# A change to a kernel

A Trainium2 kernel in raw Bass. Each change is traced through the code before it is run; then its result is given, and at the end why.

## The inputs

From the reference program:

~~~python
kernel_name = 'mk_metaformer_d1_conv_nchw256_r4_6d8907'
~~~

The reference program's inputs, by name, type and shape:

~~~text
x: float32 [32, 64, 56, 56]
L0_conv_move1_bias: float32 [64]
L0_conv_w3: float32 [64, 64, 3, 3]
L0_conv_bn1_gamma: float32 [64]
L0_conv_bn1_beta: float32 [64]
L0_conv_bn1_mean: float32 [64]
L0_conv_bn1_var: float32 [64]
L0_conv_prelu1_move: float32 [64]
L0_conv_prelu1_slope: float32 [64]
L0_conv_prelu1_bias: float32 [64]
L0_conv_move2_bias: float32 [64]
L0_conv_w_pw: float32 [64, 64, 1, 1]
L0_conv_bn2_gamma: float32 [64]
L0_conv_bn2_beta: float32 [64]
L0_conv_bn2_mean: float32 [64]
L0_conv_bn2_var: float32 [64]
L0_conv_prelu2_move: float32 [64]
L0_conv_prelu2_slope: float32 [64]
L0_conv_prelu2_bias: float32 [64]
L0_ffn_gate_w: float32 [64, 8]
L0_ffn_gate_b: float32 [8]
L0_ffn_w1: float32 [8, 64, 256]
L0_ffn_b1: float32 [8, 256]
L0_ffn_w2: float32 [8, 256, 64]
L0_ffn_b2: float32 [8, 64]
~~~

## The kernel

This version passes the check below. Parts that the changes do not touch are left out, as marked.

~~~python
import concourse.bass as bass
from concourse import mybir
from contextlib import ExitStack
def metaformer_kernel(nc, x, move1, w3, g1, be1, mu1, va1, pm1, ps1, pb1, move2, w_pw,
                      g2, be2, mu2, va2, pm2, ps2, pb2, gate_w, gate_b, w1, b1, w2, b2, out):
    fp32, bf16 = mybir.dt.float32, mybir.dt.bfloat16
    i32, u32 = mybir.dt.int32, mybir.dt.uint32
    ALU, ACT, AX = mybir.AluOpType, mybir.ActivationFunctionType, mybir.AxisListType
    ds = bass.ds
    IMAGES, C, H, W = x.shape
    E, _, F = w1.shape
    HW = H * W
    PAIRS = IMAGES // 2
    P = 2 * C
    TOKENS = IMAGES * HW
    CAPACITY = -(-5 * TOKENS // (4 * E))
    CHUNK_ROWS = 8
    NCH = H // CHUNK_ROWS
    CW = CHUNK_ROWS * W
    TILES = -(-HW // P)
    LAST = HW - (TILES - 1) * P
    SLOTS = 2 * TILES
    assert 2 * LAST == P
    GROUP = 4
    RGROUP = 3
    NG = -(-TILES // RGROUP)
    ME = 2 * E
    GW = P + 2 * E
    HP, WP = H + 2, W + 2
    TAPS = 9
    XBUF, ZBUF = 4, 3
    GATE, TOKEN, KIND = C, C + 1, C + 2
    UNIT = C + 3
    PLACE = 4
    WIDE = 3 * C
    SUPER = 256
    SUB = SUPER // P
    TP = TOKENS // 2
    GROUPS = E * (E + 1) // 2
    group_at = [e * (2 * E + 1 - e) // 2 for e in range(E + 1)]
    NSUP = (TP + GROUPS * (SUPER - 1)) // SUPER
    BLOCKS0 = (HW + GROUPS * (SUPER - 1)) // SUPER
    BLOCKS1 = -(-HW // SUPER)
    BLOCKS = BLOCKS0 + BLOCKS1 * (PAIRS - 1)
    PACK = 1 << (HW + SUPER).bit_length()
    MID = 128
    assert NSUP - MID <= 256 and PACK * NSUP < 1 << 24
    HC = F // C
    KT = F // P
    WCOLS = F + 2 * KT * C + 2 * KT + 1
    W2_AT, B1_AT, B2_AT = F, F + 2 * KT * C, F + 2 * KT * C + 2 * KT
    RING = 8
    STRIDE = 12
    LOAD_AT, STORE_AFTER, ADD_AT, LAG = 63, 19, 62, 13
    GROUPS_AT = (5, 6, 7, 8, 9, 10, 11)
    SIDE = 2 * STRIDE
    ROUNDS = 7
    assert SIDE % RING == 0 and LOAD_AT >= LAG + BLOCKS0 - 1
    assert all(LOAD_AT + n * STRIDE - LAG >= (HW * (n + 1) + GROUPS * (SUPER - 1)) // SUPER - 1 for n in range(2 * ROUNDS + 1))
    assert LOAD_AT + ROUNDS * SIDE <= NSUP and ADD_AT + ROUNDS * SIDE < NSUP
    PIECES = (13, 12)
    assert sum(PIECES) == TILES and PIECES[0] * GROUPS + GROUPS <= 512
    FILL_ROW, OPEN_ROW = 32, 64
    KROWS = OPEN_ROW + 1
    piece_at = [sum(PIECES[:q]) for q in range(len(PIECES))]
    NPIECE = len(PIECES)
    EPS_C, EPS_T, EPS_BN = 1e-6, 1e-5, 1e-5
    LIMIT = 10000.0
# ... lines 69 to 73 left out
    NROWS = BLOCKS * SUPER
    SPARE = RING * SUB * P + 1
    rows = nc.dram_tensor("pairs_by_group", (PLACE * (NROWS + 1), UNIT), fp32).ap()
    row_pairs = rows[PLACE:, :].rearrange("(r u) w -> r (u w)", u=PLACE)[:, 0:2 * UNIT]
    done = nc.dram_tensor("results_by_pair", (PLACE * (SPARE + TP), C), fp32).ap()
    done_pairs = done[PLACE * SPARE:, :].rearrange("(t u) c -> t (u c)", u=PLACE)[:, 0:P]
    wtab = nc.dram_tensor("weights_by_group", (GROUPS, P, WCOLS), fp32).ap()
    x2d = nc.dram_tensor("block_output", (PAIRS, P, HW), fp32).ap()
    x_v = x.rearrange("(n i) c h w -> n (i c) (h w)", i=2)
    out_v = out.rearrange("(n i) c h w -> n (i c) (h w)", i=2)
    PJ = 28
    PP = HW // PJ
# ... lines 86 to 88 left out
    with ctx:
        def sb(name, shape, dt=fp32):
            return ctx.enter_context(nc.sbuf_tensor(name, shape, dt))
        def sem(name):
            return ctx.enter_context(nc.semaphore(name))
        taken = {}
        def part_of(t, p, *shape):
            n = 1
            for d in shape:
                n *= d
            at = taken.get(t.name, 0)
            taken[t.name] = at + n
            names = "abc"[:len(shape)]
            dims = {k: d for k, d in zip(names, shape)}
            return t[0:p, at:at + n].rearrange(f"p ({' '.join(names)}) -> p {' '.join(names)}", **dims)
        X = sb("X", [P, XBUF * HW])
        Z = sb("Z", [P, ZBUF * HW])
        S1 = sb("S1", [P, 2, HP, WP], bf16)
        X2 = sb("X2", [P, TILES * P])
        ROWS = sb("ROWS", [P, 2, TILES, 3 * UNIT])
        SQ = sb("SQ", [P, 2, CW])
# ... lines 110 to 117 left out
        SSQ = sb("SSQ", [P, 2, SLOTS])
        SQR = sb("SQR", [P, 2, RGROUP, P])
        LOGS = sb("LOGS", [P, 2, SLOTS, E])
# ... lines 121 to 159 left out
        WB = sb("WB", [P, TAPS + 1, P], bf16)
        W3 = part_of(X2, P, C * TAPS)
        ABSW = part_of(X2, P, C * TAPS)
        SW = part_of(X2, P, TAPS + 1, P)
        WPW = sb("WPW", [P, C])
        ABSP = sb("ABSP", [P, C])
        PARAMS = ("va1", "va2", "g1", "g2", "be1", "be2", "mu1", "mu2",
                  "pm1", "pm2", "pb1", "pb2", "ps1", "ps2", "move1", "move2")
        NPAR = len(PARAMS)
        PROWS = NPAR + E * HC + E
        prow = sb("prow", [PROWS, P])
        par = sb("par", [P, PROWS])
        cst = sb("cst", [P, 32])
        biasrow = sb("biasrow", [KROWS, RGROUP, GW], bf16)
        RT = part_of(X, P, RING, SUB, 2 * UNIT)
        RTH = RT.rearrange("p r j (h w) -> p r j h w", h=2)
        XT = part_of(X, P, 2, SUPER)
        HB = part_of(X, P, 2, HC, SUPER)
        WR = part_of(X, P, RING, WCOLS)
        YS = part_of(X, P, 2, SUPER)
        Y2 = part_of(N1S, P, SUB, P)
        SGN = part_of(N1S, P, SUB, P)
        PAIRNO = sb("PAIRNO", [P, RING, SUB], u32)
        SPARES = sb("SPARES", [P, RING, SUB])
        FINITE = part_of(N1S, P, SUB, P).bitcast(i32)
        RES = part_of(X, P, RING, SUB, WIDE)
        PAD = sb("PAD", [P, 2, UNIT])
        BB = sb("BB", [P, GROUPS, 2 * KT + 1])
        RX = ROWS[:].rearrange("p a k r -> p (a k r)")
        kinds = part_of(N2S, 1, NSUP)
        bank = [ctx.enter_context(nc.psum_tensor(f"bank{n}", [P, 512], fp32)) for n in range(8)]
        CEN, VARP, CONV, PW, SPREAD, PRE = bank[0], bank[1], bank[2:4], bank[4], bank[5], bank[7]
        second = [g > 0 and group_slot[g] == group_slot[g - 1] for g in range(NG)]
        ROWP = [PRE if second[g] else bank[6] for g in range(NG)]
# ... lines 194 to 249 left out
        s_x2s = [sem(f"block_stored_{j}") for j in range(NCH)]
# ... lines 251 to 255 left out
        s_rt = [sem(f"super_rows_loaded_{k}") for k in range(RING)]
# ... lines 257 to 267 left out
        s_g = sem("gating_step")
        s_res = sem("result_ready")
        s_wide = sem("result_widened")
        s_back = [sem(f"results_scattered_{k}") for k in range(RING)]
        s_rx = [sem("block_even_loaded"), sem("block_odd_loaded")]
        s_in3 = [sem("tokens_even_loaded"), sem("tokens_odd_loaded")]
# ... lines 274 to 278 left out
        FILLS = 26
        GATE_AT = 3 * P
        VAR_STEP = 3
        ROUTE_AT = (0, 0, 5, 7, 8, 11, 12, 14, 14, 14, 15, 17, 17, 18, 24, 24, 27, 31)
        SLICES = 5
        NROUTE = ROUTE_AT[-1]
        GSTEPS = 4
        def wait(eng, s, count):
            if isinstance(count, int) and count <= 0:
                return
            eng.wait_ge(s, count)
        def wait_apart(eng, s, count):
            wait(eng, s, count)
            if not isinstance(count, int):
                eng.sem_inc(s_past, 1)
        def super_tiles(eng, first, end, one):
            passes = (end - first) // RING
            if passes:
                with eng.Fori(0, passes) as n:
                    for u in range(RING):
                        one(n * RING + (first + u), (first + u) % RING)
            for k in range(first + passes * RING, end):
                one(k, k % RING)
        class Pair:
            def __init__(self, n, odd):
                self.n, self.odd = n, odd
            def x(self, c=0, width=HW):
                return ds((self.n % XBUF) * HW + c, width)
            def z(self, c=0, width=CW):
                return ds((self.n % ZBUF) * HW + c, width)
        def software_pipeline(eng, stage, constants=None):
            def run(i, odd):
                pick = lambda k: Pair(i + k, (odd + k) % 2)
                static = isinstance(i, int)
                ok = lambda k: not static or 0 <= i + k < PAIRS
                stage(*(pick(k) if ok(k) else None for k in (2, 1, 0, -1, -2)))
            run(-2, 0)
            if constants:
                eng.wait_ge(constants, 1)
            for i in range(-1, 4):
                run(i, i % 2)
            with eng.Fori(0, PAIRS // 2 - 3) as n:
                run(n * 2 + 4, 0)
                run(n * 2 + 5, 1)
            for i in range(PAIRS - 2, PAIRS + 1):
                run(i, i % 2)
        def hidden(q):
            return (bank[2][:, 0:SUPER], bank[3][:, 0:SUPER], bank[2][:, SUPER:2 * SUPER], bank[4][:, 0:SUPER])[q]
        def image_bank(odd, g):
            return bank[1] if (odd + g) % 2 == 0 else bank[6]
        def units(p):
            return ROWS[:, p.odd].rearrange("p k (u w) -> p k u w", w=UNIT)
        def T3(odd):
            w = PJ * P
            return Z[0:PP, odd * w:odd * w + w]
        def centered(c, alone):
            return SPREAD if alone and c % 2 else CEN
        WTAB_DMAS = E * (2 + 2 * KT) + 1
# ... lines 337 to 341 left out
        def _(pool):
            n = [0]
            def step(ins):
                n[0] += 1
                ins.then_inc(s_fill, 1)
            def fence():
                pool.wait_ge(s_fill, n[0])
# ... lines 349 to 389 left out
            for h in range(2):
                b = slice(h * C, h * C + C)
                first, last = biases[b, :, :, h], par[b, NPAR + E * HC:PROWS]
                for e in range(E):
                    g, m, k = slice(group_at[e], group_at[e + 1]), E - e, 3 * (h * E + e)
                    pool.tensor_copy(BB[b, g, 0:KT], first[:, e:e + 1, :].to_broadcast([C, m, KT])).then_inc(s_bb, 1)
                    pool.wait_ge(s_bb, k + 1)
                    pool.tensor_copy(BB[b, g, KT:2 * KT], first[:, e:E, :]).then_inc(s_bb, 1)
                    pool.wait_ge(s_bb, k + 2)
                    pool.tensor_copy(BB[b, g, 2 * KT], last[:, e:E] if h else last[:, e:e + 1].to_broadcast([C, m])).then_inc(s_bb, 1)
                    pool.wait_ge(s_bb, k + 3)
            def add_block(p, j):
                wait_apart(pool, s_q2, p.n * NCH + j + 1)
                wait_apart(pool, s_x2s[j], p.n * 16)
                old = next(g for g in range(NG) if last_chunk[g] >= j and (g + 1) * RGROUP * P >= (j + 1) * CW
                           or g == NG - 1)
                wait(pool, s_tr, (p.n - 1) * NG + old + 1)
                pool.tensor_tensor(X2[:, j * CW:(j + 1) * CW], Z[:, p.z(j * CW)], X[:, p.x(j * CW, CW)],
                                   ALU.add).then_inc(s_x2, 1)
            def scatter_tiles(p, first, end):
                for k in range(first, end):
                    m = P if k < TILES - 1 else LAST
                    pool.indirect_dma_start(
                        rows, bass.IndirectOffsetOnAxis(ap=idx[0:m, p.odd, k:k + 1], axis=0),
                        ROWS[0:m, p.odd, k, :], None).then_inc(s_sc[p.odd][k // RGROUP], 16)
            def one_pass(con, rou, sca):
                for c in range(NCH):
                    late, j = (con, c - 1) if c else (rou, NCH - 1)
                    if sca and c:
                        if c == 1:
                            wait_apart(pool, s_rr, sca.n + 1)
                            wait_apart(pool, s_rw, sca.n + 1)
                            wait_apart(pool, s_pad, sca.n * 16 + 16)
                        scatter_tiles(sca, (c - 1) * TILES // (NCH - 1), c * TILES // (NCH - 1))
                    if late:
                        add_block(late, j)
            def run(i, odd):
                pick = lambda k: Pair(i + k, (odd + k) % 2) if not isinstance(i, int) or 0 <= i + k < PAIRS else None
                one_pass(pick(0), pick(-1), pick(-2))
            for i in range(4):
                run(i, i % 2)
            with pool.Fori(0, PAIRS // 2 - 2) as n_i:
                run(n_i * 2 + 4, 0)
                run(n_i * 2 + 5, 1)
            for i in range(PAIRS, PAIRS + 2):
                run(i, i % 2)
            def scatter_super(k, u):
                wait_apart(pool, s_wide, k + 1)
                wait_apart(pool, s_pt, min(k + 6, NSUP) if isinstance(k, int) else k + 6)
                for j in range(SUB):
                    pool.indirect_dma_start(
                        done, bass.IndirectOffsetOnAxis(ap=PAIRNO[:, u, j:j + 1], axis=0),
                        RES[:, u, j, :], None,
                    ).then_inc(s_back[u], 16)
            super_tiles(pool, 0, NSUP, scatter_super)
        @block.sync
        def _(sp):
            def load(p):
                sp.dma_start(X[:, p.x()], x_v[ds(p.n, 1)].rearrange("a p m -> (a p) m")).then_inc(s_x[p.odd], 16)
            load(Pair(0, 0))
            for k, ap in enumerate((va1, va2, g1, g2, be1, be2, mu1, mu2)):
# ... lines 451 to 458 left out
            def load_block(q, odd):
                if isinstance(q, int) and q == 0:
                    for j in range(NCH):
                        sp.wait_ge(s_x2s[j], 16 * PAIRS)
                sp.dma_start(RX[:, odd * HW:odd * HW + HW], x2d[ds(q, 1)].rearrange("a p m -> (a p) m")).then_inc(s_rx[odd], 16)
            load(Pair(1, 1))
# ... lines 465 to 467 left out
            def clear_blocks(n):
                at, m = (n * BLOCKS1 + BLOCKS0 - BLOCKS1, BLOCKS1) if n else (0, BLOCKS0)
                wait(sp, s_pad, n * 16)
                sp.dma_start(row_pairs[at * SUPER:(at + m) * SUPER, :].rearrange("(b p) c -> p b c", p=P),
                             PAD[:].rearrange("p j c -> p (j c)").unsqueeze(1).to_broadcast([P, m * SUB, 2 * UNIT])
                             ).then_inc(s_pad, 16)
            def store_block(n, j):
                c = slice(j * CW, (j + 1) * CW)
                wait(sp, s_x2, n * NCH + j + 1)
                sp.dma_start(x2d[n, :, c], X2[:, c]).then_inc(s_x2s[j], 16)
            def group_weights(e):
                g, m = slice(group_at[e], group_at[e + 1]), E - e
                sp.dma_start(wtab[g, 0:C, 0:F], w1[e:e + 1].to_broadcast([m, C, F])).then_inc(s_wtab, 16)
                sp.dma_start(wtab[g, C:P, 0:F], w1[e:E]).then_inc(s_wtab, 16)
                for t in range(KT):
                    rest = w2[e:E, t * P:(t + 1) * P, :]
                    for h, part in ((0, rest[0:1].to_broadcast([m, P, C])), (1, rest)):
                        at = W2_AT + (h * KT + t) * C
                        sp.dma_start(wtab[g, :, at:at + C], part).then_inc(s_wtab, 16)
            sp.wait_ge(s_fill, FILLS)
            clear_blocks(0)
            for n in range(PAIRS):
                for j in range(NCH):
                    store_block(n, j)
                if n + XBUF < PAIRS:
                    load(Pair(n + XBUF, n % 2))
                if n + 1 < PAIRS:
                    clear_blocks(n + 1)
                if 1 <= n <= E:
# ... lines 497 to 501 left out
            for k in range(2):
                for g in range(NG):
                    sp.wait_ge(s_sc[k][g], 16 * scatters[g] * (PAIRS // 2))
            first_rows = row_pairs[0:NSUP * SUPER, :].rearrange("(b r) c -> r c b", r=SUPER)
            sp.dma_start(kinds[:, :], first_rows[0, KIND:KIND + 1, :], allow_slow_non_contiguous=True).then_inc(s_kind, 16)
            def load_rows(k, u):
                sp.dma_start(RT[:, u], row_pairs[ds(k * SUPER, SUPER), :].rearrange("(p j) c -> p j c", j=SUB)).then_inc(s_rt[u], 16)
            def load_weights(k, u):
                group = sp.value_load(kinds[0:1, ds(k, 1)].bitcast(i32), min_val=0, max_val=GROUPS - 1)
                sp.dma_start(WR[:, u], wtab[ds(group, 1)].rearrange("a p w -> (a p) w")).then_inc(s_rt[u], 16)
            def super_tile(k, u):
                wait_apart(sp, s_res, k - RING + 1)
                load_rows(k, u)
                load_weights(k, u)
            def results_back(q, odd):
                last = LOAD_AT - LAG + odd * STRIDE
                for u in range(RING):
                    wait_apart(sp, s_back[u], (q - odd) * (SIDE * 16 * SUB // RING // 2) + ((last - u) // RING + 1) * (16 * SUB))
            for u in range(RING):
                load_rows(u, u)
# ... lines 522 to 527 left out
            def load3(q, odd):
                results_back(q, odd)
                wait(sp, s_c3, NG3 * (q - 1))
                sp.dma_start(T3(odd).rearrange("p (j c) -> p j c", c=P), done_v[ds(q, 1)].rearrange("a p j c -> (a p) j c")).then_inc(s_in3[odd], 16)
            def reload(q, odd):
                wait(sp, s_out[odd], (q - odd) * 8)
                load_block(q, odd)
            def store3(q, odd):
                wait(sp, s_c3, NG3 * (q + 1))
                sp.dma_start(out_v[ds(q, 1)].rearrange("a p m -> (a p) m"),
                             RX[:, odd * HW:odd * HW + HW]).then_inc(s_out[odd], 16)
            def two_pairs(i, first=False):
                for r in range(SIDE):
                    k = LOAD_AT + r
                    super_tile(i * SIDE + k, k % RING)
                    for odd in range(2):
                        if r == odd * STRIDE:
                            load3(i * 2 + odd, odd)
                            if not first:
                                reload(i * 2 + odd, odd)
                        if (r - STORE_AFTER - odd * STRIDE) % SIDE == 0 and not (first and r < STORE_AFTER):
                            store3(i * 2 + odd if r >= STORE_AFTER + odd * STRIDE else i * 2 + odd - 2, odd)
            super_tiles(sp, RING, LOAD_AT, super_tile)
            two_pairs(0, True)
            with sp.Fori(0, ROUNDS - 1) as i_n:
                two_pairs(i_n + 1)
            q = 2 * ROUNDS
            super_tiles(sp, LOAD_AT + ROUNDS * SIDE, NSUP, super_tile)
            load3(q, 0)
            reload(q, 0)
            store3(q - 1, 1)
            for u in range(RING):
                sp.wait_ge(s_back[u], 16 * SUB * len(range(u, NSUP, RING)))
            load3(q + 1, 1)
            reload(q + 1, 1)
            store3(q, 0)
            store3(q + 1, 1)
            for k in range(2):
                sp.wait_ge(s_out[k], 16 * PAIRS // 2)
        @block.tensor
        def _(pe):
            mm = nc.tensor.matmul
            pe.wait_ge(s_fill, FILLS)
            def parameters():
                pe.wait_ge(s_setstep, 1)
                nc.tensor.transpose(PRE[0:P, 0:PROWS], prow[:, :], ident[0:PROWS, 0:PROWS]).then_inc(s_setp, 1)
            def sign_weights():
                pe.wait_ge(s_gate, 48)
                mm(PW[:, GATE_AT:GATE_AT + E], center[:, :], gw2[:, :], start=True, stop=True)
                pe.wait_ge(s_sgn, 4)
                for t0 in range(0, TAPS + 1, GROUP):
                    bk = (CONV[0], CONV[1], PW)[t0 // GROUP]
                    for t in range(t0, min(t0 + GROUP, TAPS + 1)):
                        last = nc.tensor.transpose(bk[:, (t - t0) * P:(t - t0 + 1) * P], SW[:, t, :], ident[:, :])
                    last.then_inc(s_setp, 1)
            def bias_row():
                pe.wait_ge(s_gw, 1)
                mm(PRE[0:KROWS, 0:GW], col(CB).to_broadcast([P, KROWS]), row_weights[:, :],
                   start=True, stop=True).then_inc(s_setp, 1)
            def center_chunk(cen, c, alone):
                wait(pe, s_sq, cen.n * NCH + c - alone)
                mm(centered(c, alone)[:, 0:CW], center[:, :], X[:, cen.x(c * CW, CW)],
                   start=True, stop=True).then_inc(s_cen, 1)
                if alone and c == 3:
                    parameters()
                if alone and c == 4:
                    sign_weights()
                if alone and c == NCH - 1:
                    bias_row()
            def group_piece(p, q):
                n, k0 = PIECES[q], piece_at[q]
                pe.wait_ge(s_t2c, p.n + 1)
                wait(pe, s_pv, p.n * NPIECE + q)
                if q == 0:
                    mm(PRE[:, SUM2:SUM2 + GROUPS], ones[0:TILES, :], tile_tot2[0:TILES, :], start=True, stop=True)
                mm(PRE[:, 0:n * GROUPS], upper[:, :], onegroup[:, k0:k0 + n, :].rearrange("p k g -> p (k g)"),
                   start=True, stop=False)
                for k in range(n):
                    last = mm(PRE[:, k * GROUPS:(k + 1) * GROUPS],
                              earlier2[:, k0 + k:k0 + k + 1].to_broadcast([KROWS, P]), tile_tot2[:, :],
                              start=False, stop=k == n - 1)
                last.then_inc(s_pq, 1)
            def one_pass(cen, nor, con, rou, old):
                alone = not (nor or con)
                for c in range(NCH):
# ... lines 613 to 629 left out
                    if norm:
                        if c == 1:
                            pe.wait_ge(s_r1, norm.n + 1)
                        wait(pe, s_xn, norm.n * NCH + jn)
                        mm(SPREAD[:, 0:CW], pick_bc[:, jn, :], RSTD1[:, :], start=True, stop=True).then_inc(s_bc, 1)
                    if late:
                        pe.wait_ge(s_s2, late.n * NCH + j + 1)
                        wait(pe, s_z2, late.n * NCH + j)
                        mm(PW[:, 0:CW], WB[:, TAPS, :], S2[:, (late.odd + j) % 2, :], start=True, stop=True).then_inc(s_pw, 1)
                    if for_rows:
                        for g in range(NG):
# ... lines 641 to 646 left out
                            else:
                                wait(pe, s_st, for_rows.n * NG + (before[-1] + 1 if before else 0))
                            if g == 0 and isinstance(for_rows.n, int) and for_rows.n == 0:
                                pe.wait_ge(s_br, 1)
# ... lines 651 to 658 left out
                    if rou and c == 5:
# ... lines 660 to 664 left out
                        last.then_inc(s_t2, 1)
                        mm(PRE[:, SUM0:SUM0 + E], ones[0:SLOTS, :], tile_tot[:, :], start=True, stop=True)
                        mm(PRE[:, 0:SLOTS * E], upper[:, :], onehot[:].rearrange("p s e -> p (s e)"),
                           start=True, stop=False)
                        by_expert = PRE[:, 0:SLOTS * E].rearrange("p (s e) -> p e s", e=E)
                        for e in range(E):
                            last = mm(by_expert[:, e, :], tile_tot[:, e:e + 1].to_broadcast([SLOTS, P]), earlier[:, :],
                                      start=False, stop=e == E - 1)
                        last.then_inc(s_pf, 1)
                    if cen:
# ... lines 675 to 681 left out
                    if rou and c == 4:
                        pe.wait_ge(s_oh, rou.n + 1)
                        for e in range(E):
                            last = mm(PRE[0:SLOTS, TOT0 + e:TOT0 + e + 1], onehot[:, :, e], ones[:, 0:1],
                                      start=True, stop=True)
                        last.then_inc(s_tt, 1)
                    if rou and c == 6:
                        group_piece(rou, 1)
            software_pipeline(pe, one_pass, s_const)
            PT, YT, YB = bank[0], bank[5], bank[7]
            def super_pass(k, ring, t=True, l1=True, l2=True, back=True):
                if t:
                    u = (ring + 1) % RING
                    wait(pe, s_rt[u], (k + 1 - u) * (32 // RING) + 32)
                    wait_apart(pe, s_xt, k + 1)
                    for d in range(SUB):
                        for h in range(2):
                            last = mm(PT[h * C:h * C + C, d * P:(d + 1) * P], RTH[:, u, d, h, 0:C], ident[:, :],
                                      start=True, stop=True)
                    last.then_inc(s_pt, 1)
                if l1:
                    wait(pe, s_xt, k + 1)
                    wait(pe, s_ha, k)
                    wait(pe, s_hb, k)
                    for q in range(HC):
                        b = slice(q % 2 * C, q % 2 * C + C)
                        mm(hidden(q), WR[b, ring, q // 2 * P:(q // 2 + 1) * P], XT[b, ring % 2, :],
                           start=True, stop=True).then_inc(s_h, 1)
                if l2:
                    b = (ring - 1) % RING
                    wait(pe, s_ha, k)
                    wait(pe, s_hb, k)
                    wait(pe, s_ys, k - 1)
                    for q in range(HC):
                        h = q % 2
                        at = W2_AT + (h * KT + q // 2) * C
                        last = mm(YT[h * C:h * C + C, 0:SUPER], WR[:, b, at:at + C], HB[:, b % 2, q, :],
                                  start=q < 2, stop=q >= HC - 2)
                    last.then_inc(s_y, 1)
                if back:
                    b = ring % 2
                    wait(pe, s_ys, k - 1)
                    wait_apart(pe, s_g, (k - 3) * GSTEPS + 1)
                    for d in range(SUB):
                        last = nc.tensor.transpose(YB[:, d * P:(d + 1) * P], YS[:, b, d * P:(d + 1) * P], ident[:, :])
                    last.then_inc(s_yb, 1)
            super_pass(-1, -1 % RING, l1=False, l2=False, back=False)
            super_pass(0, 0, l2=False, back=False)
            super_pass(1, 1, back=False)
            def image_group(q, odd, g):
                if g == 0:
                    wait(pe, s_in3[odd], (q - odd) * 8 + 16)
                wait(pe, s_c3, q * NG3 + g - 1)
                for j in range(GROUP):
                    t = (g * GROUP + j) * P
                    last = nc.tensor.transpose(image_bank(odd, g)[:, j * PP:(j + 1) * PP], T3(odd)[:, t:t + P], ident[0:PP, 0:PP])
                last.then_inc(s_t3, 1)
            super_pass(2, 2)
            super_tiles(pe, 3, ADD_AT, super_pass)
            def two_pairs(i):
                for r in range(SIDE):
                    k = ADD_AT + r
                    super_pass(i * SIDE + k, k % RING)
                    if r % STRIDE in GROUPS_AT:
                        image_group(i * 2 + r // STRIDE, r // STRIDE, GROUPS_AT.index(r % STRIDE))
            two_pairs(0)
            with pe.Fori(0, ROUNDS - 1) as i_n:
                two_pairs(i_n + 1)
            for k in range(ADD_AT + ROUNDS * SIDE, NSUP - 1):
                super_pass(k, k % RING)
            super_pass(NSUP - 1, (NSUP - 1) % RING, t=False)
            super_pass(NSUP, NSUP % RING, t=False, l1=False)
            super_pass(NSUP + 1, (NSUP + 1) % RING, t=False, l1=False, l2=False)
            for q in range(2 * ROUNDS, PAIRS):
                for g in range(NG3):
                    image_group(q, q % 2, g)
        @block.scalar
        def _(act):
            A = nc.scalar.activation
# ... lines 761 to 771 left out
            def one_pass(cen, nor, con, rou, old):
                for c in range(NCH):
                    late, j = (con, c - 1) if c else (rou, NCH - 1)
                    norm, jn = (nor, c - 1) if c else (con, NCH - 1)
                    for_rows, rows_slot = (con, c) if c >= 2 else (rou, c + NCH)
                    if nor and c == 0:
                        act.wait_ge(s_v1, nor.n + 1)
                        A(RA1[:, :], VAR1[:, :], ACT.Abs_reciprocal_sqrt).then_inc(s_sd1, 1)
                    if cen:
                        act.wait_ge(s_cen, cen.n * NCH + c + 1)
                        wait_apart(act, s_x2, (cen.n - ZBUF) * NCH + c + 1)
                        src = centered(c, not (nor or con))[:, 0:CW]
                        A(Z[:, cen.z(c * CW)], src, ACT.Copy).then_inc(s_xc, 1)
                        wait(act, s_vp, cen.n * NCH + c - 1)
                        A(SQ[:, (cen.odd + c) % 2, :], src, ACT.Square).then_inc(s_sq, 1)
# ... lines 787 to 813 left out
                    if rou and c == 6:
                        wait(act, s_sl, (rou.n + 1) * SLICES)
                        A(units(rou)[:, :, 2, 0:C], units(rou)[:, :, 0, 0:C], ACT.Copy).then_inc(s_rw, 1)
                    if for_rows:
                        r, odd = for_rows.n, for_rows.odd
                        for g in range(NG):
# ... lines 820 to 826 left out
                            A(LOGS[:, odd].rearrange("p (h k) e -> p k h e", h=2)[:, g * RGROUP:g * RGROUP + n],
                              src[:, :, P:GW].rearrange("p k (h e) -> p k h e", h=2), ACT.Copy)
                            wait(act, s_sc[odd][g], (r - odd) * 8 * scatters[g])
                            A(units(for_rows)[:, g * RGROUP:g * RGROUP + n, 0:2, 0:C],
                              src[:, :, 0:P].rearrange("p k (h c) -> p k h c", h=2), ACT.Copy)
                            wait(act, s_st, r * NG + g - 1)
                            for i in range(n):
                                for h in range(2):
                                    k = h * TILES + group_tiles[g][i]
                                    m = P if k % TILES < TILES - 1 else LAST
                                    last = A(SQR[0:m, (odd * NG + g) % 2, i, h * C:h * C + C], src[0:m, i, h * C:h * C + C], ACT.Square,
                                             accum_out=SSQ[0:m, odd, k:k + 1])
                            last.then_inc(s_st, 1)
            software_pipeline(act, one_pass, s_const)
            PT, YT = bank[0], bank[5]
            def super_pass(k, ring, t=True, h=True, y=True, wide=True):
                if t:
                    b = (ring + 1) % 2
                    wait(act, s_pt, k + 2)
                    wait(act, s_h, HC * k)
                    A(XT[:, b, :], PT[:, 0:SUPER], ACT.Copy).then_inc(s_xt, 1)
                if h:
                    wait(act, s_y, k - 1)
                    for q in (1, 0, 2):
                        wait(act, s_h, HC * k + (2 if q == 1 else HC - 1))
                        at = B1_AT + q % 2 * KT + q // 2
                        last = A(HB[:, ring % 2, q, :], hidden(q), ACT.Relu, bias=WR[:, ring, at:at + 1])
                    last.then_inc(s_ha, 1)
                if wide:
                    u = (ring - 3) % RING
                    wait_apart(act, s_res, k - 2)
                    A(RES[:, u, :, P:WIDE], RES[:, u, :, 0:C], ACT.Copy).then_inc(s_wide, 1)
                if y:
                    b = (ring - 1) % RING
                    wait(act, s_y, k)
                    wait_apart(act, s_yb, k - 2)
                    A(YS[:, b % 2, :], YT[:, 0:SUPER], ACT.Identity,
                      bias=WR[:, b, B2_AT:B2_AT + 1]).then_inc(s_ys, 1)
            super_pass(-1, -1 % RING, h=False, y=False, wide=False)
            super_pass(0, 0, y=False, wide=False)
            super_pass(1, 1, wide=False)
            super_pass(2, 2, wide=False)
            super_tiles(act, 3, NSUP - 1, super_pass)
            super_pass(NSUP - 1, (NSUP - 1) % RING, t=False)
            super_pass(NSUP, NSUP % RING, t=False, h=False)
            super_pass(NSUP + 1, (NSUP + 1) % RING, t=False, h=False, y=False)
            super_pass(NSUP + 2, (NSUP + 2) % RING, t=False, h=False, y=False)
        @block.vector
        def _(dve):
            V = nc.vector
            n = [0]
            def step(ins):
                n[0] += 1
                ins.then_inc(s_setstep, 1)
                dve.wait_ge(s_setstep, n[0])
            V.memset(SW[:], 0.0).then_inc(s_zero, 1)
            V.memset(S1[:].bitcast(u32), 0)
            V.memset(X2[:, HW:TILES * P], 0.0)
            V.memset(base[:], -1.0)
            V.memset(fill[:], float(SUPER))
# ... lines 887 to 931 left out
            def part16(t):
                return t[0:KROWS].rearrange("p a b -> p (a b)")[:, 0:GW]
# ... lines 934 to 947 left out
            def route(p, c):
                r = [ROUTE_AT[c]]
                def op(ins, s=None):
                    if s is not None:
                        ins.then_inc(s, 1)
                        return
                    r[0] += 1
                    ins.then_inc(s_route, 1)
                    wait(dve, s_route, p.n * NROUTE + r[0])
# ... lines 957 to 1011 left out
                def piece(q):
                    n, k = PIECES[q], slice(piece_at[q], piece_at[q] + PIECES[q])
                    dve.wait_ge(s_pq, p.n * NPIECE + q + 1)
                    op(V.tensor_tensor(rowsel2[:, 0:n, :], PRE[:, 0:n * GROUPS].rearrange("p (k g) -> p k g", g=GROUPS),
                                       onegroup[:, k, :], ALU.mult), s_pv)
                def piece_rows(q):
                    n, k = PIECES[q], slice(piece_at[q], piece_at[q] + PIECES[q])
                    dve.wait_ge(s_pv, p.n * NPIECE + q + 1)
                    op(V.tensor_reduce(rowid[:, k], rowsel2[:, 0:n, :], AX.X, ALU.add))
# ... lines 1021 to 1068 left out
            def scale_rows(p, i):
                k = slice(i * TILES // SLICES, (i + 1) * TILES // SLICES)
                n = k.stop - k.start
                both = units(p)[:, k, 0:2, 0:C]
                V.tensor_tensor(both, both, images(rst[:])[:, k].unsqueeze(3).to_broadcast([P, n, 2, C]),
                                ALU.mult).then_inc(s_sl, 1)
            def one_pass(cen, nor, con, rou, old):
                for c in range(NCH):
# ... lines 1077 to 1079 left out
                    if first:
                        wait(dve, s_vp, (nor.n + 1) * NCH)
                        V.tensor_scalar(VAR1[:, :], VARP[0:2 * NCH, 0:CW], EPS_C, None, ALU.add).then_inc(s_v1, 1)
                    if con:
                        dve.wait_ge(s_cv, con.n * NCH + c + 1)
# ... lines 1085 to 1106 left out
                    if con:
                        dve.wait_ge(s_n1, con.n * NCH + c + 1)
                        z = Z[:, con.z(c * CW)]
                        V.scalar_tensor_tensor(out=z, in0=N1[:, c % 2, :], scalar=col(OM1), in1=z,
                                               op0=ALU.mult, op1=ALU.add).then_inc(s_q1, 1)
                    if first:
                        wait(dve, s_nw, nor.n * 2 + 2)
                        wait(dve, s_bc, nor.n * NCH)
# ... lines 1115 to 1131 left out
                    if rou and c in (3, 4):
                        scale_rows(rou, 0 if c == 3 else 2)
                    if rou and c == 4:
                        scale_rows(rou, 3)
            software_pipeline(dve, one_pass)
            for c in (14, 15, 16):
                route(Pair(PAIRS - 1, (PAIRS - 1) % 2), c)
            YB = bank[7]
            def super_pass(k, ring, h=True, fin=True):
                if h:
                    wait(dve, s_h, HC * k + HC)
                    wait(dve, s_y, k - 1)
                    q = HC - 1
                    at = B1_AT + q % 2 * KT + q // 2
                    V.tensor_scalar(HB[:, ring % 2, q, :], hidden(q), WR[:, ring, at:at + 1],
                                    0.0, ALU.add, ALU.max).then_inc(s_hb, 1)
                if fin:
                    u = (ring - 2) % RING
                    g = [0]
                    def gstep(ins, wait=wait):
                        g[0] += 1
                        ins.then_inc(s_g, 1)
                        wait(dve, s_g, (k - 2) * GSTEPS + g[0])
                    wait_apart(dve, s_res, k - 2)
                    wait_apart(dve, s_back[u], (k - 2 - u) * (16 * SUB // RING))
                    wait(dve, s_yb, k - 1)
                    gstep(V.tensor_tensor(Y2[:].rearrange("p j (h c) -> p j h c", h=2),
                                          YB[:, 0:SUB * P].rearrange("p (j h c) -> p j h c", j=SUB, h=2),
                                          RTH[:, u, :, :, GATE:GATE + 1].to_broadcast([P, SUB, 2, C]), ALU.mult))
                    V.tensor_tensor(PAIRNO[:, u, :], RT[:, u, :, TOKEN], SPARES[:, u, :], ALU.max)
                    V.tensor_scalar(FINITE[:], Y2[:], 0.0, 0.0, ALU.mult, ALU.is_equal)
                    gstep(V.tensor_scalar(SGN[:], Y2[:], 0.0, None, ALU.is_gt))
                    gstep(V.scalar_tensor_tensor(out=SGN[:], in0=Y2[:], scalar=0.0, in1=SGN[:], op0=ALU.is_lt, op1=ALU.subtract))
                    gstep(V.tensor_scalar(RES[:, u, :, 0:P], SGN[:], -LIMIT, None, ALU.mult), wait_apart)
                    V.copy_predicated(RES[:, u, :, 0:P], FINITE[:], Y2[:]).then_inc(s_res, 1)
                    assert g[0] == GSTEPS
            def add_group(q, odd, g):
                if g == 0:
                    wait_apart(dve, s_rx[odd], (q - odd) * 8 + 16)
                wait(dve, s_t3, q * NG3 + g + 1)
                part = RX[:, odd * HW:odd * HW + HW].rearrange("p (t j) -> p j t", j=PJ)[:, g * GROUP:(g + 1) * GROUP, :]
                V.scalar_tensor_tensor(out=part, in0=image_bank(odd, g)[:, 0:GROUP * PP].rearrange("p (j t) -> p j t", t=PP),
                                       scalar=col(CB), in1=part, op0=ALU.add, op1=ALU.add).then_inc(s_c3, 1)
            super_pass(0, 0, fin=False)
            super_pass(1, 1, fin=False)
            super_pass(2, 2)
            super_tiles(dve, 3, ADD_AT, super_pass)
            with dve.Fori(0, ROUNDS) as i_n:
                for r in range(SIDE):
                    k = ADD_AT + r
                    super_pass(i_n * SIDE + k, k % RING)
                    if r % STRIDE in GROUPS_AT:
                        add_group(i_n * 2 + r // STRIDE, r // STRIDE, GROUPS_AT.index(r % STRIDE))
            for k in range(ADD_AT + ROUNDS * SIDE, NSUP + 2):
                super_pass(k, k % RING, h=k < NSUP)
            for q in range(2 * ROUNDS, PAIRS):
                for g in range(NG3):
                    add_group(q, q % 2, g)
_INS = ['x', 'L0_conv_move1_bias', 'L0_conv_w3', 'L0_conv_bn1_gamma', 'L0_conv_bn1_beta', 'L0_conv_bn1_mean',
        'L0_conv_bn1_var', 'L0_conv_prelu1_move', 'L0_conv_prelu1_slope', 'L0_conv_prelu1_bias', 'L0_conv_move2_bias',
        'L0_conv_w_pw', 'L0_conv_bn2_gamma', 'L0_conv_bn2_beta', 'L0_conv_bn2_mean', 'L0_conv_bn2_var',
        'L0_conv_prelu2_move', 'L0_conv_prelu2_slope', 'L0_conv_prelu2_bias', 'L0_ffn_gate_w', 'L0_ffn_gate_b',
        'L0_ffn_w1', 'L0_ffn_b1', 'L0_ffn_w2', 'L0_ffn_b2']
def kernel(**inputs):
# ... lines 1196 to 1198 left out
    from concourse.bass_utils import run_bass_kernel_spmd as _run
    nc = _bacc.Bacc("TRN2", target_bir_lowering=False, num_devices=1)
    arrays, args = {}, []
    for name in _INS:
        a = _np.ascontiguousarray(inputs[name])
        arrays[f"in_{name}_dram"] = a
        args.append(nc.dram_tensor(f"in_{name}_dram", a.shape, _mybir.dt.from_np(a.dtype), kind="ExternalInput").ap())
    shape = inputs['x'].shape
    args.append(nc.dram_tensor("out_0_dram", shape, _mybir.dt.float32, kind="ExternalOutput").ap())
# ... lines 1208 to 1211 left out
~~~

## The check

Each version is built for the chip and then run in the instruction-level simulator with its race detector on. The run must end, and the outputs must be finite and agree with the reference within bounds. A version can fail by a data race, a semaphore race, a deadlock, NaN or inf, wrong values, a read of memory that it has not written, or a refusal by the build. The simulator fills memory that was never written with NaN and refuses most reads of bytes that still belong to an earlier tile. The race detector takes semaphore waits and drains, with what follows from them, as order. Queue order serves between TensorE's matmuls and transposes, except in the row-tile case below; on another engine it does not order a compute instruction's write after an earlier compute instruction's read, whatever the distance. It also counts as data races, when nothing orders them, two engines on one PSUM bank and 32-partition quadrant, reads included; two matmuls from different row tiles of one tiling mode into one bank and quadrant; and two Pool instructions in which different Q7 cores both read or both write the same 16 partitions, the cores being counted from each operand's start partition. A wait on an engine's compute instruction covers its earlier compute instructions. Most reads of SBUF or PSUM bytes last written under another tensor's name are refused, padding included.

## Change 1, to the kernel above

~~~diff
--- before.py
+++ after.py
@@ -49,9 +49,9 @@
     KT = F // P
     WCOLS = F + 2 * KT * C + 2 * KT + 1
     W2_AT, B1_AT, B2_AT = F, F + 2 * KT * C, F + 2 * KT * C + 2 * KT
-    RING = 8
+    RING = 12
     STRIDE = 12
-    LOAD_AT, STORE_AFTER, ADD_AT, LAG = 63, 19, 62, 13
+    LOAD_AT, LOAD_FROM, STORE_AFTER, ADD_AT, LAG = 63, 4, 23, 62, 13
     GROUPS_AT = (5, 6, 7, 8, 9, 10, 11)
     SIDE = 2 * STRIDE
     ROUNDS = 7
@@ -172,6 +172,7 @@
         cst = sb("cst", [P, 32])
         biasrow = sb("biasrow", [KROWS, RGROUP, GW], bf16)
         RT = part_of(X, P, RING, SUB, 2 * UNIT)
+        S1F = S1[:].rearrange("p a h w -> p (a h w)").bitcast(fp32)
         RTH = RT.rearrange("p r j (h w) -> p r j h w", h=2)
         XT = part_of(X, P, 2, SUPER)
         HB = part_of(X, P, 2, HC, SUPER)
@@ -182,7 +183,8 @@
         PAIRNO = sb("PAIRNO", [P, RING, SUB], u32)
         SPARES = sb("SPARES", [P, RING, SUB])
         FINITE = part_of(N1S, P, SUB, P).bitcast(i32)
-        RES = part_of(X, P, RING, SUB, WIDE)
+        RES = [(X2[:] if u < 8 else S1F)[:, u % 8 * SUB * WIDE:(u % 8 + 1) * SUB * WIDE].rearrange("p (j w) -> p j w", j=SUB)
+               for u in range(RING)]
         PAD = sb("PAD", [P, 2, UNIT])
         BB = sb("BB", [P, GROUPS, 2 * KT + 1])
         RX = ROWS[:].rearrange("p a k r -> p (a k r)")
@@ -296,9 +298,9 @@
             if passes:
                 with eng.Fori(0, passes) as n:
                     for u in range(RING):
-                        one(n * RING + (first + u), (first + u) % RING)
+                        one(n * RING + (first + u), (first + u) % RING, n + (first + u) // RING)
             for k in range(first + passes * RING, end):
-                one(k, k % RING)
+                one(k, k % RING, k // RING)
         class Pair:
             def __init__(self, n, odd):
                 self.n, self.odd = n, odd
@@ -433,13 +435,13 @@
                 run(n_i * 2 + 5, 1)
             for i in range(PAIRS, PAIRS + 2):
                 run(i, i % 2)
-            def scatter_super(k, u):
+            def scatter_super(k, u, lap):
                 wait_apart(pool, s_wide, k + 1)
                 wait_apart(pool, s_pt, min(k + 6, NSUP) if isinstance(k, int) else k + 6)
                 for j in range(SUB):
                     pool.indirect_dma_start(
                         done, bass.IndirectOffsetOnAxis(ap=PAIRNO[:, u, j:j + 1], axis=0),
-                        RES[:, u, j, :], None,
+                        RES[u][:, j, :], None,
                     ).then_inc(s_back[u], 16)
             super_tiles(pool, 0, NSUP, scatter_super)
         @block.sync
@@ -509,7 +511,7 @@
             def load_weights(k, u):
                 group = sp.value_load(kinds[0:1, ds(k, 1)].bitcast(i32), min_val=0, max_val=GROUPS - 1)
                 sp.dma_start(WR[:, u], wtab[ds(group, 1)].rearrange("a p w -> (a p) w")).then_inc(s_rt[u], 16)
-            def super_tile(k, u):
+            def super_tile(k, u, lap):
                 wait_apart(sp, s_res, k - RING + 1)
                 load_rows(k, u)
                 load_weights(k, u)
@@ -539,9 +541,9 @@
             def two_pairs(i, first=False):
                 for r in range(SIDE):
                     k = LOAD_AT + r
-                    super_tile(i * SIDE + k, k % RING)
+                    super_tile(i * SIDE + k, k % RING, i * (SIDE // RING) + k // RING)
                     for odd in range(2):
-                        if r == odd * STRIDE:
+                        if r == odd * STRIDE + LOAD_FROM:
                             load3(i * 2 + odd, odd)
                             if not first:
                                 reload(i * 2 + odd, odd)
@@ -689,10 +691,10 @@
                         group_piece(rou, 1)
             software_pipeline(pe, one_pass, s_const)
             PT, YT, YB = bank[0], bank[5], bank[7]
-            def super_pass(k, ring, t=True, l1=True, l2=True, back=True):
+            def super_pass(k, ring, lap, t=True, l1=True, l2=True, back=True):
                 if t:
                     u = (ring + 1) % RING
-                    wait(pe, s_rt[u], (k + 1 - u) * (32 // RING) + 32)
+                    wait(pe, s_rt[u], (lap + (ring + 1) // RING) * 32 + 32)
                     wait_apart(pe, s_xt, k + 1)
                     for d in range(SUB):
                         for h in range(2):
@@ -725,9 +727,9 @@
                     for d in range(SUB):
                         last = nc.tensor.transpose(YB[:, d * P:(d + 1) * P], YS[:, b, d * P:(d + 1) * P], ident[:, :])
                     last.then_inc(s_yb, 1)
-            super_pass(-1, -1 % RING, l1=False, l2=False, back=False)
-            super_pass(0, 0, l2=False, back=False)
-            super_pass(1, 1, back=False)
+            super_pass(-1, -1 % RING, -1, l1=False, l2=False, back=False)
+            super_pass(0, 0, 0, l2=False, back=False)
+            super_pass(1, 1, 0, back=False)
             def image_group(q, odd, g):
                 if g == 0:
                     wait(pe, s_in3[odd], (q - odd) * 8 + 16)
@@ -736,22 +738,22 @@
                     t = (g * GROUP + j) * P
                     last = nc.tensor.transpose(image_bank(odd, g)[:, j * PP:(j + 1) * PP], T3(odd)[:, t:t + P], ident[0:PP, 0:PP])
                 last.then_inc(s_t3, 1)
-            super_pass(2, 2)
+            super_pass(2, 2, 0)
             super_tiles(pe, 3, ADD_AT, super_pass)
             def two_pairs(i):
                 for r in range(SIDE):
                     k = ADD_AT + r
-                    super_pass(i * SIDE + k, k % RING)
+                    super_pass(i * SIDE + k, k % RING, i * (SIDE // RING) + k // RING)
                     if r % STRIDE in GROUPS_AT:
                         image_group(i * 2 + r // STRIDE, r // STRIDE, GROUPS_AT.index(r % STRIDE))
             two_pairs(0)
             with pe.Fori(0, ROUNDS - 1) as i_n:
                 two_pairs(i_n + 1)
             for k in range(ADD_AT + ROUNDS * SIDE, NSUP - 1):
-                super_pass(k, k % RING)
-            super_pass(NSUP - 1, (NSUP - 1) % RING, t=False)
-            super_pass(NSUP, NSUP % RING, t=False, l1=False)
-            super_pass(NSUP + 1, (NSUP + 1) % RING, t=False, l1=False, l2=False)
+                super_pass(k, k % RING, k // RING)
+            super_pass(NSUP - 1, (NSUP - 1) % RING, (NSUP - 1) // RING, t=False)
+            super_pass(NSUP, NSUP % RING, NSUP // RING, t=False, l1=False)
+            super_pass(NSUP + 1, (NSUP + 1) % RING, (NSUP + 1) // RING, t=False, l1=False, l2=False)
             for q in range(2 * ROUNDS, PAIRS):
                 for g in range(NG3):
                     image_group(q, q % 2, g)
@@ -839,7 +841,7 @@
                             last.then_inc(s_st, 1)
             software_pipeline(act, one_pass, s_const)
             PT, YT = bank[0], bank[5]
-            def super_pass(k, ring, t=True, h=True, y=True, wide=True):
+            def super_pass(k, ring, lap=None, t=True, h=True, y=True, wide=True):
                 if t:
                     b = (ring + 1) % 2
                     wait(act, s_pt, k + 2)
@@ -855,7 +857,7 @@
                 if wide:
                     u = (ring - 3) % RING
                     wait_apart(act, s_res, k - 2)
-                    A(RES[:, u, :, P:WIDE], RES[:, u, :, 0:C], ACT.Copy).then_inc(s_wide, 1)
+                    A(RES[u][:, :, P:WIDE], RES[u][:, :, 0:C], ACT.Copy).then_inc(s_wide, 1)
                 if y:
                     b = (ring - 1) % RING
                     wait(act, s_y, k)
@@ -1137,7 +1139,7 @@
             for c in (14, 15, 16):
                 route(Pair(PAIRS - 1, (PAIRS - 1) % 2), c)
             YB = bank[7]
-            def super_pass(k, ring, h=True, fin=True):
+            def super_pass(k, ring, lap, h=True, fin=True):
                 if h:
                     wait(dve, s_h, HC * k + HC)
                     wait(dve, s_y, k - 1)
@@ -1153,7 +1155,7 @@
                         ins.then_inc(s_g, 1)
                         wait(dve, s_g, (k - 2) * GSTEPS + g[0])
                     wait_apart(dve, s_res, k - 2)
-                    wait_apart(dve, s_back[u], (k - 2 - u) * (16 * SUB // RING))
+                    wait_apart(dve, s_back[u], (lap + (ring - 2) // RING) * (16 * SUB))
                     wait(dve, s_yb, k - 1)
                     gstep(V.tensor_tensor(Y2[:].rearrange("p j (h c) -> p j h c", h=2),
                                           YB[:, 0:SUB * P].rearrange("p (j h c) -> p j h c", j=SUB, h=2),
@@ -1162,8 +1164,8 @@
                     V.tensor_scalar(FINITE[:], Y2[:], 0.0, 0.0, ALU.mult, ALU.is_equal)
                     gstep(V.tensor_scalar(SGN[:], Y2[:], 0.0, None, ALU.is_gt))
                     gstep(V.scalar_tensor_tensor(out=SGN[:], in0=Y2[:], scalar=0.0, in1=SGN[:], op0=ALU.is_lt, op1=ALU.subtract))
-                    gstep(V.tensor_scalar(RES[:, u, :, 0:P], SGN[:], -LIMIT, None, ALU.mult), wait_apart)
-                    V.copy_predicated(RES[:, u, :, 0:P], FINITE[:], Y2[:]).then_inc(s_res, 1)
+                    gstep(V.tensor_scalar(RES[u][:, :, 0:P], SGN[:], -LIMIT, None, ALU.mult), wait_apart)
+                    V.copy_predicated(RES[u][:, :, 0:P], FINITE[:], Y2[:]).then_inc(s_res, 1)
                     assert g[0] == GSTEPS
             def add_group(q, odd, g):
                 if g == 0:
@@ -1172,18 +1174,20 @@
                 part = RX[:, odd * HW:odd * HW + HW].rearrange("p (t j) -> p j t", j=PJ)[:, g * GROUP:(g + 1) * GROUP, :]
                 V.scalar_tensor_tensor(out=part, in0=image_bank(odd, g)[:, 0:GROUP * PP].rearrange("p (j t) -> p j t", t=PP),
                                        scalar=col(CB), in1=part, op0=ALU.add, op1=ALU.add).then_inc(s_c3, 1)
-            super_pass(0, 0, fin=False)
-            super_pass(1, 1, fin=False)
-            super_pass(2, 2)
+            for j in range(NCH):
+                dve.wait_ge(s_x2s[j], 16 * PAIRS)
+            super_pass(0, 0, 0, fin=False)
+            super_pass(1, 1, 0, fin=False)
+            super_pass(2, 2, 0)
             super_tiles(dve, 3, ADD_AT, super_pass)
             with dve.Fori(0, ROUNDS) as i_n:
                 for r in range(SIDE):
                     k = ADD_AT + r
-                    super_pass(i_n * SIDE + k, k % RING)
+                    super_pass(i_n * SIDE + k, k % RING, i_n * (SIDE // RING) + k // RING)
                     if r % STRIDE in GROUPS_AT:
                         add_group(i_n * 2 + r // STRIDE, r // STRIDE, GROUPS_AT.index(r % STRIDE))
             for k in range(ADD_AT + ROUNDS * SIDE, NSUP + 2):
-                super_pass(k, k % RING, h=k < NSUP)
+                super_pass(k, k % RING, k // RING, h=k < NSUP)
             for q in range(2 * ROUNDS, PAIRS):
                 for g in range(NG3):
                     add_group(q, q % 2, g)
~~~

### Trace

1. The diff, in order.
- Constants: `RING` 8→12, `LOAD_FROM = 4` is new, `STORE_AFTER` 19→23.
- `S1F`: fp32 view of `S1`. `RES`: moved out of `X` into twelve views, eight in `X2` and four in `S1F`.
- `super_tiles`: passes a lap as third argument.
- Pool `scatter_super`: takes the lap, reads `RES[u]`; its `s_wide` and `s_pt` waits are kept.
- SP: `super_tile` takes a lap; `load3` and `reload` move to `r == odd * STRIDE + LOAD_FROM`.
- PE: the `s_rt[u]` wait is counted from the lap. ACT: `RES[u]` in the widening copy.
- DVE: the `s_back[u]` wait is counted from the lap, `RES[u]` in the last writes, and new `s_x2s[j]` waits stand before the super passes.

2. Sizes. `sum(PIECES) == TILES` gives 25 tiles, and `2 * LAST == P` with P = 128 gives HW = 3136. The tail `q = 2 * ROUNDS` handles pairs 14 and 15, so PAIRS = 16 and TP = 50176. `PIECES[0] * GROUPS + GROUPS <= 512` bounds GROUPS by 36. `LOAD_AT + ROUNDS * SIDE <= NSUP` requires NSUP ≥ 231. With E = 8, GROUPS = 36 and NSUP = (50176 + 9180) // 256 = 231, the only fit. SUB = 2, HC = 4, KT = 2, WCOLS = 517, UNIT = 67.

3. Does the larger ring fit `X`? RT 12·2·134 = 3216, XT 512, HB 2048, WR 12·517 = 6204, YS 512: 12492 of 12544 fp32 columns. It fits. `X2` is 3200 wide and eight slots need 3072; `S1F` is 2·58·58/2 = 3364 wide and four slots need 1536. PAIRNO and SPARES grow by 64 bytes per partition together. `done` grows with SPARE. The statements that fill SPARES are left out.

4. Are the moved `RES` bytes free when DVE first writes them? First write: `super_pass(2, 2, 0)`, slot 0 in `X2`. Block stores read `X2`; `dve.wait_ge(s_x2s[j], 16 * PAIRS)` covers every one of them and, through them, the Pool adds. PE's reads of `X2` and `S1` precede its super passes, and `wait(dve, s_yb, k - 1)` is met only by later PE work; the Trainium skill has matmuls completing in program order. ACT work on `S1` precedes `s_xt`, which PE's waits carry to DVE. ACT reads `RES[u]` columns 0:C after `s_res`, Pool reads all 192 after `s_wide`, each under the name that was written. This closes.

5. Lap counts. PE, k = -1: ring 11, lap -1, (-1 + 1)·32 + 32 = 32 on slot 0. k = 11: ring 11, lap 0, u = 0, 64, the second load of slot 0. k = 62: ring 2, lap 5, 5·32 + 32 = 192 on slot 3, holding supers 3, 15, 27, 39, 51, 63: six loads of 32. DVE, k = 12: ring 0, lap 1, (1 - 1)·32 = 0 for super 10, first use of slot 10. k = 14: u = 0, lap 1, 32, one lap scattered. In the rounds SIDE // RING = 2 laps per trip. These agree.

6. Could SP stall at the moved `load3`? For pair q it follows `super_tile(67 + 12q)`, which needs `s_res` ≥ 56 + 12q. `results_back` for q = 0 asks for supers to 50; for odd, to 62 at k = 79. The per-pair term is 24·32 // 12 // 2 = 32, so 64 for two pairs, two laps. Scatter 50 wants `s_pt` ≥ 56, available with super 67 loaded. PE takes group 0 of pair q after pass 67 + 12q, whose transpose needs super 68 + 12q; SP issues that after `load3`, needing `s_res` 57 + 12q only. No cycle here.

7. Stores: r = 23 for even pairs, and (r - 35) % 24 == 0, r = 11, for odd ones of the previous trip. `store3(0)` at trip 0, r = 23 comes before `reload(2)` at trip 1, r = 4; `store3(1)` at r = 11 precedes `reload(3)` at r = 16. At k = 86 the wait is for pair 0's groups, ending at DVE pass 73, with supers to 86 loaded. Closed.

8. SP's slot reuse: `wait_apart(sp, s_res, k - RING + 1)` for k = 12 is 1, super 0's result, behind all reads of RT and WR slot 0. Final `s_back` waits use `len(range(u, NSUP, RING))`, matching the scatter counts.

9. Pool's loop. `super_tiles(pool, 0, NSUP, scatter_super)` with RING = 12 gives passes = 231 // 12 = 19, so the `Fori` covers k = 0 to 227 and the static tail 228 to 230. The wait inside is `min(k + 6, NSUP) if isinstance(k, int) else k + 6`. Is the clamp active for every k above 225? In the loop k is `n * RING + (first + u)`, a runtime expression, so no clamp applies there. First trip: k = 0 asks 6, k = 11 asks 17. Middle trip n = 9: k = 108 asks 114. Last trip n = 18: k = 216 asks 222, k = 225 asks 231, k = 226 asks 232, k = 227 asks 233.

10. How high does `s_pt` go? Its only printed increment is `last.then_inc(s_pt, 1)` under `if t:`, run for k = -1 to NSUP - 2; the passes at NSUP - 1, NSUP and NSUP + 1 have `t=False`. That is 231 increments. Pool's wait for 232 can never be met. With ring 8, 231 // 8 = 28 passes ended at k = 223, asking 229, and supers 224 to 230 were clamped. The longer ring leaves only a three-super tail.

11. Consequence: supers 226 to 230 are never scattered. Slot 10 (226 % 12) stops one scatter short, so SP's `sp.wait_ge(s_back[u], 16 * SUB * len(range(u, NSUP, RING)))` blocks for u = 10, `load3(q + 1, 1)` is never issued, and PE and DVE wait for pair 15.

12. Weighing: buffer moves, laps and SP schedule close on the printed lines. The unclamped `s_pt` wait fails on every schedule, near the end of the run. Forecast: Pool stops at super 226 and the run hangs.

Verdict before the run: it deadlocks (chance of passing: 4 in 100).

### Result

The version deadlocked.

~~~text
DeadlockException: Deadlock detected!
simulate(): machine quiescent with 5 timeline(s) still parked — deadlock:
  The program has branches, so an instruction said to be still to come may never run.
  Core 0: PL is stuck at I-1271 (EventSemaphore, just before kernel.py:442): super_transposed (Sem199) is 231 and must be >= 232. Everything found on this core that adds to it has run; PE I-8351 (Matmult, kernel.py:701) is the last in program order.
  Core 0: SP is stuck at I-3650 (EventSemaphore, just after kernel.py:539): results_scattered_0 (Sem210) is 608 and must be >= 640. PL I-1146 (DMACopy, kernel.py:442) adds 16 on each pass of its loop, and PL is stuck in that loop at I-1271; 3 more instructions would add to it.
  Core 0: DVE is stuck at I-14569 (EventSemaphore, just before kernel.py:1175): block_odd_loaded (Sem223) is 112 and must be >= 128. SP I-3664 (DMACopy, kernel.py:465) would add 16, but comes 13 instructions after I-3650, where SP is stuck.
  Core 0: PE is stuck at I-8454 (EventSemaphore, just before kernel.py:739): tokens_odd_loaded (Sem225) is 112 and must be >= 128. SP I-3662 (DMACopy, kernel.py:533) would add 16, but comes 12 instructions after I-3650, where SP is stuck.
  Core 0: ACT is stuck at I-14589 (EventSemaphore, just after kernel.py:860): barrier_Pool_Activation_PE_DVE_SP_release (Sem97) is 0 and must be >= 1. PL I-14598 (EventSemaphore) would add 4, but comes 32 instructions after I-1271, where PL is stuck.
~~~

## Trying a fix

Steps 9 and 10 found this: `Sem199` ends at 231, while the looped `scatter_super` asks 232 for super 226. SP's 608 against 640 is slot 0 missing super 228, waited before slot 10. The repair must make supers 226 to 230 static, so that `min(k + 6, NSUP)` applies.

~~~diff
--- before.py
+++ after.py
@@ -444,5 +444,6 @@
                         RES[u][:, j, :], None,
                     ).then_inc(s_back[u], 16)
-            super_tiles(pool, 0, NSUP, scatter_super)
+            super_tiles(pool, 0, NSUP - 5, scatter_super)
+            super_tiles(pool, NSUP - 5, NSUP, scatter_super)
         @block.sync
         def _(sp):
~~~

The first call loops over 226 // 12 = 18 passes, supers 0 to 215, asking at most 221; 216 to 225 are static. The second has no loop and clamps 226 to 230 at 231. Slots stay k % RING, and every super is scattered once, so slot 0 reaches 640. The engines had nearly finished, which speaks for the moved buffers. What remains is a race in the last scatters and pair 15, or a wrong value, and nothing printed shows one. Chance of passing: 88 in 100.

The patched version passed the check.

The run confirms that the unclamped wait was the fault, and shows no second one in the check; the patched version was not run on a chip. The patch cures it and keeps the ring of 12, giving up one pass of Pool's hardware loop for unrolled code. "must make supers 226 to 230 static" is too wide: 228 to 230 already were, so only 226 and 227 had to change.

## Why change 1 failed

The rule that decides: a wait above the total of its semaphore's increments is met on no schedule, and `min(k + 6, NSUP)` guards only a k that is a Python integer. It comes from code and message; the Trainium skill's page on debugging hangs lists unsatisfiable waits as a cause, so a chip would hang too. Before the change, the looped supers ended at 223, asking 229.

The trace in hindsight. The forecast was right. Steps 9 and 10 decided it, and their counts hold: the loop asks 232 for super 226, and the semaphore ends at 231.

Step 11, "blocks for u = 10", is false: slot 0 misses super 228, and the loop tests u = 0 first, so SP stops there. Slot 10's shortfall is real but is not reached.

Step 10's "supers 224 to 230 were clamped" is loose: all seven pass through the `min`, but 224 asks 230 and 225 asks 231 unaltered; the clamp changes only 226 to 230.

Step 4 rested partly on left-out lines of `one_pass` for the use of `S1`. The patched version keeps the moved `RES`, the laps and the SP schedule, which settles those doubts for the check.

To carry over. When a ring or unroll length changes, recompute which indices fall in the hardware loop and which are unrolled, and compare the loop's last unclamped wait value with the semaphore's total increments, since a clamp guarded by `isinstance(k, int)` protects only the unrolled part.
